# A change to a kernel

A Trainium2 kernel in Tile. Each change is traced through the code before it is run; then its result is given, and at the end why.

## The kernel

This version passes the check below. Lines that stand in the diff are not repeated here, as marked.

~~~python
# ... lines 1 to 4 stand in the diff
from concourse.bass import ds
from concourse.masks import make_identity
from concourse._compat import with_exitstack
F32 = mybir.dt.float32
I32 = mybir.dt.int32
AF = mybir.ActivationFunctionType
ALU = mybir.AluOpType
AX = mybir.AxisListType
PSUM = bass.MemoryType.PSUM
DRAM = bass.MemoryType.DRAM
P = 128
D = 128
GT = 8
GE = GT * P
W = 128
# ... lines 20 to 26 stand in the diff
    tc: tile.TileContext,
    n_edges: int,
    x: bass.AP,
# ... lines 30 to 35 stand in the diff
    we1: bass.AP,
    be1: bass.AP,
    we2: bass.AP,
    be2: bass.AP,
    wn1: bass.AP,
    bn1: bass.AP,
    wn2: bass.AP,
    bn2: bass.AP,
    out: bass.AP,
):
    nc = tc.nc
    N = x.shape[0]
    EF = ef_t.shape[0]
    NT = src_t.shape[1]
# ... lines 50 to 330 stand in the diff
    from concourse.bass_utils import run_bass_kernel_spmd
    a = {k: np.asarray(v) for k, v in inputs.items()}
    n_edges = a["src"].shape[0]
    pad = -n_edges % GE
    def by_tile(v, fill):
        return np.pad(v, (0, pad), constant_values=fill).reshape(-1, P).T
    arrays = {
        "x": a["x"],
# ... lines 339 to 344 stand in the diff
        "we1": a["L1_gnn_We1"],
        "be1": a["L1_gnn_be1"].reshape(-1, 1),
        "we2": a["L1_gnn_We2"],
        "be2": a["L1_gnn_be2"].reshape(1, -1),
        "wn1": a["L1_gnn_Wn1"],
        "bn1": a["L1_gnn_bn1"].reshape(-1, 1),
        "wn2": a["L1_gnn_Wn2"],
        "bn2": a["L1_gnn_bn2"].reshape(1, -1),
    }
    arrays = {f"in_{k}": np.ascontiguousarray(v) for k, v in arrays.items()}
    nc = bacc.Bacc("TRN2", target_bir_lowering=False, num_devices=1)
    args = [
        nc.dram_tensor(k, v.shape, mybir.dt.from_np(v.dtype), kind="ExternalInput").ap()
        for k, v in arrays.items()
    ]
    args.append(nc.dram_tensor("out_x", a["x"].shape, F32, kind="ExternalOutput").ap())
    with tile.TileContext(nc) as tc:
        kernel_body(tc, n_edges, *args)
    r = run_bass_kernel_spmd(nc, [arrays], core_ids=[0])
    return r.results[0]["out_x"]
~~~

## The check

Each version is built for the chip and then run in the instruction-level simulator with its race detector on. The run must end, and the outputs must be finite and agree with the reference within bounds. A version can fail by a data race, a semaphore race, a deadlock, NaN or inf, wrong values, a read of memory that it has not written, or a refusal by the build. The simulator fills memory that was never written with NaN and refuses most reads of bytes that still belong to an earlier tile. Tile gives a tile its slot at its first write; tiles of one tag take their slots in the order in which the code first writes them, while other ready work may be reordered; a deadlock over slots is found when the kernel is built.

## Change 1, to the kernel above

~~~diff
--- before.py
+++ after.py
@@ -1,4 +1,4 @@
-from contextlib import ExitStack, nullcontext
+from contextlib import ExitStack
 import concourse.bass as bass
 import concourse.tile as tile
 from concourse import mybir
@@ -20,7 +20,32 @@
 WG = 512
 GL = 4
 NB = 4
+HB = 6
+OB = 3
+EB = 2
+SLACK = 3 * GE // 2
 EPS = 1e-5
+def batches_of(n_nodes):
+    batches = []
+    n0 = 0
+    while n0 < n_nodes:
+        nt = min(NB, (n_nodes - n0) // P)
+        rows = P if nt else n_nodes - n0
+        nt = max(nt, 1)
+        batches.append((n0, rows, nt))
+        n0 += rows * nt
+    return batches
+def last_groups(n_nodes, n_edges):
+    ng = -(-n_edges // GE)
+    ends = [n0 + rows * nt for n0, rows, nt in batches_of(n_nodes)]
+    return [min(ng - 1, -(-(end * n_edges // n_nodes + SLACK) // GE)) for end in ends]
+def starts_needed(n_nodes, n_edges):
+    ng = -(-n_edges // GE)
+    need = [0] * ng
+    for (n0, rows, nt), e in zip(batches_of(n_nodes), last_groups(n_nodes, n_edges)):
+        for g in range(e + 1, ng):
+            need[g] = n0 + rows * nt
+    return need
 @with_exitstack
 def kernel_body(
     ctx: ExitStack,
@@ -30,6 +55,7 @@
     src_t: bass.AP,
     dst_t: bass.AP,
     ef_t: bass.AP,
+    need: bass.AP,
     w_rel_t: bass.AP,
     w_root_t: bass.AP,
     b_rel: bass.AP,
@@ -50,281 +76,556 @@
     NG = NT // GT
     NW = -(-N // WG)
     assert NG <= 512 and N + W <= NW * WG
-    batches = []
-    n0 = 0
-    while n0 < N:
-        nt = min(NB, (N - n0) // P)
-        rows = P if nt else N - n0
-        nt = max(nt, 1)
-        batches.append((n0, rows, nt))
-        n0 += rows * nt
-    const = ctx.enter_context(tc.tile_pool(name="const", bufs=1))
-    state = ctx.enter_context(tc.tile_pool(name="state", bufs=1))
-    dram = ctx.enter_context(tc.tile_pool(name="dram", bufs=1, space=DRAM))
-    h0_d = dram.tile([N, D], F32, name="h0_d")
-    h1_d = dram.tile([N, D], F32, name="h1_d")
-    agg = state.tile([P, NW * WG], F32, name="agg")
-    keep = state.tile([P, -(-N // P), D], F32, name="keep")
-    src_sb = const.tile([P, NT], I32, name="src_sb")
-    nc.sync.dma_start(out=src_sb, in_=src_t)
-    def load(ap, name):
-        t = const.tile(list(ap.shape), F32, name=name)
-        nc.scalar.dma_start(out=t, in_=ap)
-        return t
-    w_root_sb = load(w_root_t, "w_root_sb")
-    w_rel_sb = load(w_rel_t, "w_rel_sb")
-    we1_sb, we2_sb = load(we1, "we1_sb"), load(we2, "we2_sb")
-    wn1_sb, wn2_sb = load(wn1, "wn1_sb"), load(wn2, "wn2_sb")
-    be1_sb, bn1_sb = load(be1, "be1_sb"), load(bn1, "bn1_sb")
-    def load_rows(ap, name):
-        t = const.tile([P, D], F32, name=name)
-        nc.scalar.dma_start(out=t, in_=ap.to_broadcast([P, D]))
-        return t
-    b_rel_sb = load_rows(b_rel, "b_rel_sb")
-    be2_sb = load_rows(be2, "be2_sb")
-    bn2_sb = load_rows(bn2, "bn2_sb")
-    ident = const.tile([P, P], F32, name="ident")
-    make_identity(nc, ident)
-    eps = const.tile([P, 1], F32, name="eps")
-    nc.vector.memset(eps, EPS)
-    ones_c = const.tile([P, 1], F32, name="ones_c")
-    nc.vector.memset(ones_c, 1.0)
-    ones_r = const.tile([1, P], F32, name="ones_r")
-    nc.vector.memset(ones_r, 1.0)
-    iota = const.tile([P, WG], F32, name="iota")
-    nc.gpsimd.iota(
-        iota, pattern=[[1, WG]], base=0, channel_multiplier=0,
-        allow_small_or_imprecise_dtypes=True,
-    )
-    nc.vector.memset(agg, 0.0)
-    base_i = const.tile([1, NG], I32, name="base_i")
-    rel = const.tile([P, NG, GT], F32, name="rel")
-    rest = const.tile([P, NG, GT], F32, name="rest")
-    n_rest = const.tile([1, NG], I32, name="n_rest")
-    any_rest = const.tile([1, 1], I32, name="any_rest")
-    with (
-        tc.tile_pool(name="setup", bufs=1) as sp,
-        tc.tile_pool(name="setup_ps", bufs=1, space=PSUM) as pp,
-    ):
-        dst_i = sp.tile([P, NG, GT], I32, name="dst_i")
-        nc.sync.dma_start(out=dst_i, in_=dst_t.rearrange("p (g t) -> p g t", t=GT))
-        dst_f = sp.tile([P, NG, GT], F32, name="dst_f")
-        nc.vector.tensor_copy(dst_f, dst_i)
-        nc.vector.tensor_copy(base_i, dst_i[0:1, :, 0])
-        base_f = sp.tile([1, NG], F32, name="base_f")
-        nc.vector.tensor_copy(base_f, dst_i[0:1, :, 0])
-        base_ps = pp.tile([P, NG], F32, name="base_ps")
-        nc.tensor.matmul(base_ps, ones_r, base_f, start=True, stop=True)
-        base_b = sp.tile([P, NG], F32, name="base_b")
-        nc.vector.tensor_copy(base_b, base_ps)
-        nc.vector.tensor_sub(rel, dst_f, base_b.unsqueeze(2).to_broadcast([P, NG, GT]))
-        inside = sp.tile([P, NG, GT], F32, name="inside")
-        nc.vector.tensor_scalar(inside, rel, 0.0, None, op0=ALU.is_ge)
-        nc.vector.scalar_tensor_tensor(inside, rel, float(W), inside, op0=ALU.is_lt, op1=ALU.mult)
-        gone = sp.tile([P, NG, GT], F32, name="gone")
-        nc.vector.scalar_tensor_tensor(gone, dst_f, 1.0, inside, op0=ALU.add, op1=ALU.mult)
-        nc.vector.tensor_sub(rest, dst_f, gone)
-        left = sp.tile([P, NG, GT], F32, name="left")
-        nc.vector.tensor_scalar(left, rest, 0.0, None, op0=ALU.is_ge)
-        count = sp.tile([P, NG], F32, name="count")
-        nc.vector.tensor_reduce(count, left, AX.X, ALU.add)
-        count_ps = pp.tile([1, NG], F32, name="count_ps")
-        nc.tensor.matmul(count_ps, ones_c, count, start=True, stop=True)
-        nc.vector.tensor_copy(n_rest, count_ps)
-        total = sp.tile([1, 1], F32, name="total")
-        nc.vector.tensor_reduce(total, count_ps, AX.X, ALU.add)
-        nc.vector.tensor_copy(any_rest, total)
-    def norm_relu(pool, xt, rows, nt):
-        st = pool.tile([P, NB, 6], F32, name="st")
-        mv = pool.tile([P, NB, 2], F32, name="mv")
-        for t in range(nt):
-            nc.vector.bn_stats(st[:rows, t, :], xt[:rows, t, :])
-            nc.vector.bn_aggr(mv[:rows, t, :], st[:rows, t, :])
-        sd = pool.tile([P, NB], F32, name="sd")
-        nc.scalar.activation(sd[:rows, :nt], mv[:rows, :nt, 1], AF.Sqrt, bias=eps[:rows])
-        rs = pool.tile([P, NB], F32, name="rs")
-        nc.vector.reciprocal(rs[:rows, :nt], sd[:rows, :nt])
-        nm = pool.tile([P, NB], F32, name="nm")
-        nc.vector.scalar_tensor_tensor(
-            nm[:rows, :nt], mv[:rows, :nt, 0], -1.0, rs[:rows, :nt], op0=ALU.mult, op1=ALU.mult
-        )
-        h = pool.tile([P, NB, D], F32, name="h")
-        for t in range(nt):
-            nc.scalar.activation(
-                h[:rows, t, :], xt[:rows, t, :], AF.Relu,
-                bias=nm[:rows, t : t + 1], scale=rs[:rows, t : t + 1],
-            )
-        return h
+    batches = batches_of(N)
+    ready = last_groups(N, n_edges)
+    NBT = len(batches)
     def rows_of(ap, n0, rows, nt):
         return ap[n0 : n0 + rows * nt, :].rearrange("(t p) d -> p t d", p=rows)
     def all_rows(t, rows, nt):
         return t.unsqueeze(1).to_broadcast([P, NB, D])[:rows, :nt, :]
+    const = ctx.enter_context(tc.tile_pool(name="const", bufs=1))
+    dram = ctx.enter_context(tc.tile_pool(name="dram", bufs=1, space=DRAM))
+    def single(shape, name, dtype=F32):
+        return const.tile(shape, dtype, name=name)
+    h0_d = dram.tile([N, D], F32, name="h0_d")
+    h1_d = dram.tile([N, D], F32, name="h1_d")
+    agg = single([P, NW * WG], "agg")
+    keep = single([P, -(-N // P), D], "keep")
+    src_sb = single([P, NT], "src_sb", I32)
+    rel = single([P, NG, GT], "rel")
+    base_i = single([1, NG], "base_i", I32)
+    bad_i = single([1, 1], "bad_i", I32)
+    w_root_sb, w_rel_sb = single([D, D], "w_root_sb"), single([D, D], "w_rel_sb")
+    we1_sb, we2_sb = single([EF, D], "we1_sb"), single([D, D], "we2_sb")
+    wn1_sb, wn2_sb = single([D, D], "wn1_sb"), single([D, D], "wn2_sb")
+    be1_sb, bn1_sb = single([D, 1], "be1_sb"), single([D, 1], "bn1_sb")
+    be2_sb = single([P, D], "be2_sb")
+    b_rel_r, bn2_r = single([1, NB, D], "b_rel_r"), single([1, NB, D], "bn2_r")
+    ident, iota = single([P, P], "ident"), single([P, WG], "iota")
+    eps, ones_c, ones_r = single([P, 1], "eps"), single([P, 1], "ones_c"), single([1, P], "ones_r")
     with (
-        tc.tile_pool(name="n0", bufs=3) as np_,
-        tc.tile_pool(name="n0_ps", bufs=2, space=PSUM) as pp,
+        tc.tile_pool(name="fast", bufs=1) as fp,
+        tc.tile_pool(name="fast_ps", bufs=1, space=PSUM) as pp,
     ):
-        for n0, rows, nt in batches:
-            t0 = n0 // P
-            xt = np_.tile([P, NB, D], F32, name="xt")
-            nc.sync.dma_start(out=xt[:rows, :nt, :], in_=rows_of(x, n0, rows, nt))
-            h = norm_relu(np_, xt, rows, nt)
-            nc.scalar.dma_start(out=rows_of(h0_d, n0, rows, nt), in_=h[:rows, :nt, :])
-            tp = pp.tile([P, NB, P], F32, name="tp")
+        def many(n, shape, name, dtype=F32):
+            return [fp.tile(shape, dtype, name=f"{name}{i}") for i in range(n)]
+        dst_i, = many(1, [P, NG, GT], "dst_i", I32)
+        base_f, need_f, count = (many(1, [1, NG], n)[0] for n in ("base_f", "need_f", "count"))
+        inside_n, = many(1, [P, 1], "inside_n")
+        total, = many(1, [1, 2], "total")
+        hs = many(HB, [P, GT, D], "hs")
+        oh = many(OB, [P, GT, W], "oh")
+        ef = many(EB, [EF, GE], "ef")
+        hid = many(2, [P, NB * P], "hid")
+        st, mv = many(2, [P, NB, 6], "st"), many(2, [P, NB, 2], "mv")
+        sd, rs, nm = many(2, [P, NB], "sd"), many(2, [P, NB], "rs"), many(2, [P, NB], "nm")
+        stn, = many(1, [P, NB, 6], "stn")
+        mvn, = many(1, [P, NB, 2], "mvn")
+        sdn, rsn, nmn = (many(1, [P, NB], n)[0] for n in ("sdn", "rsn", "nmn"))
+        xt = many(3, [P, NB, D], "xt")
+        h0 = many(1, [P, NB, D], "h0")
+        hT = many(3, [P, NB, P], "hT")
+        h1 = many(2, [P, NB, D], "h1")
+        hid2 = many(1, [P, NB * P], "hid2")
+        ot = many(2, [P, NB, D], "ot")
+        io_b, ap0, ap1, b3, b4, b5, b6, b7 = (
+            pp.tile([P, WG], F32, name=f"bank{i}") for i in range(8)
+        )
+        io, ap = io_b[:, :W], [ap0[:, :W], ap1[:, :W]]
+        wp = [b.rearrange("p (t d) -> p t d", d=D) for b in (b3, b4)]
+        tp = b3.rearrange("p (t d) -> p t d", d=P)
+        op = b5.rearrange("p (t d) -> p t d", d=D)
+        hp = [b6, b7]
+        AB, WB = len(ap), len(wp)
+        V, A, T, G, S = nc.vector, nc.scalar, nc.tensor, nc.gpsimd, nc.sync
+        sems, counts, seen, done = {}, {}, {}, {}
+        def inc(ins, sem, by=1):
+            if sem not in sems:
+                sems[sem], counts[sem] = tc.alloc_semaphore(f"s_{sem}"), 0
+            ins.then_inc(sems[sem], by)
+            counts[sem] += by
+            return sem, counts[sem]
+        def at(engine, *needs):
+            best = {}
+            for need_ in needs:
+                if need_ is not None:
+                    best[need_[0]] = max(best.get(need_[0], 0), need_[1])
+            for sem, n in best.items():
+                if n > seen.get((engine.engine, sem), 0):
+                    seen[engine.engine, sem] = n
+                    engine.wait_ge(sems[sem], n)
+        halves = []
+        tiles_of, last = {}, {}
+        for g in range(NG):
+            for c in range(2):
+                n = max(0, min(NB, -(-(n_edges - g * GE) // P) - c * NB))
+                tiles_of[g, c] = n
+                if n:
+                    last[g] = c
+                    halves.append((g, c))
+        place = {k: i for i, k in enumerate(halves)}
+        def fetch(layer, g):
+            for t in range(GT):
+                c = t // NB
+                if t - c * NB >= tiles_of[g, c]:
+                    continue
+                if t == 0:
+                    k = layer * NG + g
+                    at(G, done["src", 0 if g < 8 else 1], done.get(("ap", k - HB)))
+                    if layer:
+                        at(G, done["h1"])
+                ins = G.indirect_dma_start(
+                    out=hs[(layer * NG + g) % HB][:, t, :], out_offset=None,
+                    in_=h1_d if layer else x,
+                    in_offset=bass.IndirectOffsetOnAxis(
+                        ap=src_sb[:, g * GT + t : g * GT + t + 1], axis=0
+                    ),
+                )
+                done["hs", layer, g, c] = inc(ins, f"hs{(layer * NG + g) % HB}_{c}", 16)
+        def rows_in(layer, g):
+            return hs[(layer * NG + g) % HB]
+        def compare(layer, g):
+            n = tiles_of[g, 0] + tiles_of[g, 1]
+            k = layer * NG + g
+            at(V, done.get(("ap", k - OB)), done["rel"])
+            ins = V.tensor_tensor(
+                oh[k % OB][:, :n, :],
+                io.unsqueeze(1).to_broadcast([P, n, W]),
+                rel[:, g, :n].unsqueeze(2).to_broadcast([P, n, W]),
+                ALU.is_equal,
+            )
+            done["oh", k] = inc(ins, "dve")
+        def stats(layer, xr, n, rows, st_, mv_, sd_, free):
+            at(V, *free)
+            for t in range(n):
+                ins = V.bn_stats(st_[:rows, t, :], xr[:rows, t, :])
+            at(V, inc(ins, "dve"))
+            for t in range(n):
+                ins = V.bn_aggr(mv_[:rows, t, :], st_[:rows, t, :])
+            at(A, inc(ins, "dve"))
+            ins = A.activation(sd_[:rows, :n], mv_[:rows, :n, 1], AF.Sqrt, bias=eps[:rows])
+            return inc(ins, "act")
+        def scales(n, rows, mv_, sd_, rs_, nm_, deviations):
+            at(V, deviations)
+            ins = V.reciprocal(rs_[:rows, :n], sd_[:rows, :n])
+            at(V, inc(ins, "dve"))
+            ins = V.scalar_tensor_tensor(
+                nm_[:rows, :n], mv_[:rows, :n, 0], -1.0, rs_[:rows, :n], op0=ALU.mult, op1=ALU.mult
+            )
+            return inc(ins, "dve")
+        def normalized(h, xr, n, rows, rs_, nm_):
+            for t in range(n):
+                ins = A.activation(
+                    h[:rows, t, :], xr[:rows, t, :], AF.Relu,
+                    bias=nm_[:rows, t : t + 1], scale=rs_[:rows, t : t + 1],
+                )
+            return inc(ins, "act")
+        def norm_a(i):
+            g, c = halves[i]
+            xr = rows_in(0, g)[:, c * NB : (c + 1) * NB, :]
+            b = i % 2
+            done["sd", i] = stats(
+                0, xr, tiles_of[g, c], P, st[b], mv[b], sd[b],
+                (done["hs", 0, g, c], done.get(("h", i - 2))),
+            )
+        def norm_b(i):
+            g, c = halves[i]
+            xr = rows_in(0, g)[:, c * NB : (c + 1) * NB, :]
+            b, n = i % 2, tiles_of[g, c]
+            at(A, scales(n, P, mv[b], sd[b], rs[b], nm[b], done["sd", i]))
+            done["h", i] = normalized(xr, xr, n, P, rs[b], nm[b])
+        def load(g):
+            n = (tiles_of[g, 0] + tiles_of[g, 1]) * P
+            if g >= EB:
+                at(S, done["hp", place[g - EB, last[g - EB]]])
+            ins = S.dma_start(out=ef[g % EB][:, :n], in_=ef_t[:, g * GE : g * GE + n])
+            done["ef", g] = inc(ins, f"ef{g % EB}", 16)
+        def hidden(i):
+            g, c = halves[i]
+            n = tiles_of[g, c] * P
+            at(T, done["ef", g], done.get(("hid", i - 2)), done["const"])
+            ins = T.matmul(
+                hp[i % 2][:, :n], we1_sb, ef[g % EB][:, c * NB * P : c * NB * P + n],
+                start=True, stop=True,
+            )
+            done["hp", i] = inc(ins, "pe")
+            at(A, done["hp", i], done.get(("wp", i - 2)))
+            ins = A.activation(hid[i % 2][:, :n], hp[i % 2][:, :n], AF.Silu, bias=be1_sb)
+            done["hid", i] = inc(ins, "act")
+            if c == last[g] and g + EB < NG:
+                load(g + EB)
+        def weigh(i):
+            g, c = halves[i]
+            n = tiles_of[g, c]
+            at(T, done["hid", i], done.get(("msg", i - WB)), done["hT free"])
+            for t in range(n):
+                ins = T.matmul(
+                    wp[i % WB][:, t, :], hid[i % 2][:, t * P : (t + 1) * P], we2_sb,
+                    start=True, stop=True,
+                )
+            done["wp", i] = inc(ins, "pe")
+            w = wp[i % WB][:, :n, :]
+            h = rows_in(1, g)[:, c * NB : c * NB + n, :]
+            at(V, done["wp", i])
+            ins = V.tensor_add(w, w, all_rows(be2_sb, P, n))
+            at(V, inc(ins, "dve"), done["hs", 1, g, c])
+            done["msg", i] = inc(V.tensor_mul(h, w, h), "dve")
+        def scatter(layer, i):
+            g, c = halves[i]
+            k = layer * NG + g
+            at(T, done["msg", i] if layer else done["h", i], done["oh", k], done.get(("add", k - AB)))
+            for t in range(tiles_of[g, c]):
+                ins = T.matmul(
+                    ap[k % AB], rows_in(layer, g)[:, c * NB + t, :], oh[k % OB][:, c * NB + t, :],
+                    start=(c == 0 and t == 0), stop=(c == last[g] and t == tiles_of[g, c] - 1),
+                )
+            if c == last[g]:
+                done["ap", k] = inc(ins, "pe")
+        firsts = {}
+        def add(layer, g):
+            k = layer * NG + g
+            if g % GL == 0:
+                _, firsts[k // 1] = nc.values_load_multi_w_load_instructions(
+                    base_i[0:1, g : min(g + GL, NG)],
+                    engines=[mybir.EngineType.DVE], min_val=0, max_val=N - 1,
+                )
+            at(V, done["ap", k], done.get(("add", k - 1)), done["agg"])
+            window = agg[:, ds(firsts[k - g % GL][g % GL], W)]
+            done["add", k] = inc(V.tensor_add(window, window, ap[k % AB]), "dve")
+        def node_load(b):
+            n0, rows, nt = batches[b]
+            at(S, done.get(("x1", b - 3)))
+            ins = S.dma_start(out=xt[b % 3][:rows, :nt, :], in_=rows_of(x, n0, rows, nt))
+            done["xt", b] = inc(ins, f"xt{b % 3}", 16)
+        def node_root(b):
+            n0, rows, nt = batches[b]
+            xr = xt[b % 3]
+            dev = stats(0, xr, nt, rows, stn, mvn, sdn, (done["xt", b], done.get("nodes act")))
+            at(A, scales(nt, rows, mvn, sdn, rsn, nmn, dev), done.get(("tp", b - 1)))
+            at(T, normalized(h0[0], xr, nt, rows, rsn, nmn), done.get(("hT", b - 1)), done["ident"])
             for t in range(nt):
-                nc.tensor.transpose(tp[:, t, :rows], h[:rows, t, :], ident[:rows, :rows])
-            hT = np_.tile([P, NB, P], F32, name="hT")
-            nc.scalar.copy(hT[:, :nt, :rows], tp[:, :nt, :rows])
-            rp = pp.tile([P, NB, D], F32, name="rp")
-            for t in range(nt):
-                nc.tensor.matmul(rp[:rows, t, :], hT[:, t, :rows], w_root_sb, start=True, stop=True)
-            nc.vector.tensor_add(
-                xt[:rows, :nt, :], xt[:rows, :nt, :], all_rows(b_rel_sb, rows, nt)
-            )
-            nc.vector.tensor_add(
-                keep[:rows, t0 : t0 + nt, :], rp[:rows, :nt, :], xt[:rows, :nt, :]
-            )
-    def gather(hs, h_d, idx, tiles):
-        for t in range(tiles):
-            nc.gpsimd.indirect_dma_start(
-                out=hs[:, t, :], out_offset=None, in_=h_d,
-                in_offset=bass.IndirectOffsetOnAxis(ap=idx[:, t : t + 1], axis=0),
-            )
-    def weigh(pool, pp, hs, ef, tiles):
-        msg = pool.tile([P, GT, D], F32, name="msg")
-        for c in range(0, tiles, NB):
-            n = min(NB, tiles - c)
-            hp = pp.tile([P, NB * P], F32, name="hp")
-            nc.tensor.matmul(
-                hp[:, : n * P], we1_sb, ef[:, c * P : (c + n) * P], start=True, stop=True
-            )
-            hid = pool.tile([P, NB * P], F32, name="hid")
-            nc.scalar.activation(hid[:, : n * P], hp[:, : n * P], AF.Silu, bias=be1_sb)
-            wp = pp.tile([P, NB, D], F32, name="wp")
-            for t in range(n):
-                nc.tensor.matmul(
-                    wp[:, t, :], hid[:, t * P : (t + 1) * P], we2_sb, start=True, stop=True
-                )
-            nc.vector.tensor_add(msg[:, c : c + n, :], wp[:, :n, :], all_rows(be2_sb, P, n))
-            nc.vector.tensor_mul(
-                msg[:, c : c + n, :], msg[:, c : c + n, :], hs[:, c : c + n, :]
-            )
-        return msg
-    def edges(h_d, weighted, tag):
-        with (
-            tc.tile_pool(name=f"e{tag}", bufs=3) as ep,
-            tc.tile_pool(name=f"e{tag}_ps", bufs=2, space=PSUM) as pp,
-        ):
-            added = {}
-            for g in range(NG):
-                if g % GL == 0:
-                    with tc.issue_after(added[g - GL]) if g else nullcontext():
-                        _, firsts = nc.values_load_multi_w_load_instructions(
-                            base_i[0:1, g : min(g + GL, NG)],
-                            engines=[mybir.EngineType.DVE], min_val=0, max_val=N - 1,
-                        )
-                tiles = min(GT, -(-(n_edges - g * GE) // P))
-                hs = ep.tile([P, GT, D], F32, name="hs", bufs=4)
-                gather(hs, h_d, src_sb[:, g * GT : (g + 1) * GT], tiles)
-                if weighted:
-                    ef = ep.tile([EF, GE], F32, name="ef")
-                    nc.sync.dma_start(
-                        out=ef[:, : tiles * P], in_=ef_t[:, g * GE : g * GE + tiles * P]
-                    )
-                oh = ep.tile([P, GT, W], F32, name="oh", bufs=2)
-                nc.vector.tensor_tensor(
-                    oh[:, :tiles, :],
-                    iota[:, :W].unsqueeze(1).to_broadcast([P, tiles, W]),
-                    rel[:, g, :tiles].unsqueeze(2).to_broadcast([P, tiles, W]),
-                    ALU.is_equal,
-                )
-                msg = weigh(ep, pp, hs, ef, tiles) if weighted else hs
-                ap = pp.tile([P, W], F32, name="ap")
-                for t in range(tiles):
-                    nc.tensor.matmul(
-                        ap, msg[:, t, :], oh[:, t, :], start=(t == 0), stop=(t == tiles - 1)
-                    )
-                window = agg[:, ds(firsts[g % GL], W)]
-                added[g] = nc.vector.tensor_add(window, window, ap).ins
-        with (
-            tc.tile_pool(name=f"r{tag}", bufs=1) as ep,
-            tc.tile_pool(name=f"r{tag}_ps", bufs=2, space=PSUM) as pp,
-        ):
-            some = nc.values_load(any_rest[0:1, 0:1], min_val=0, max_val=NT * P)
-            with tc.If(some > 0):
-                with tc.For_i(0, NG, 1) as g:
-                    n = nc.values_load(n_rest[0:1, ds(g, 1)], min_val=0, max_val=GE)
-                    with tc.If(n > 0):
-                        idx = ep.tile([P, GT], I32, name="idx")
-                        nc.sync.dma_start(out=idx, in_=src_t[:, ds(g * GT, GT)])
-                        far = ep.tile([P, GT], F32, name="far")
-                        nc.vector.tensor_copy(
-                            far, rest.rearrange("p g t -> p (g t)")[:, ds(g * GT, GT)]
-                        )
-                        hs = ep.tile([P, GT, D], F32, name="hs")
-                        gather(hs, h_d, idx, GT)
-                        msg = hs
-                        if weighted:
-                            ef = ep.tile([EF, GE], F32, name="ef")
-                            nc.sync.dma_start(out=ef, in_=ef_t[:, ds(g * GE, GE)])
-                            msg = weigh(ep, pp, hs, ef, GT)
-                        for w in range(NW):
-                            off = ep.tile([P, GT], F32, name="off", bufs=2)
-                            nc.vector.tensor_scalar_add(off, far, float(-w * WG))
-                            oh = ep.tile([P, GT, WG], F32, name="oh")
-                            nc.vector.tensor_tensor(
-                                oh,
-                                iota.unsqueeze(1).to_broadcast([P, GT, WG]),
-                                off.unsqueeze(2).to_broadcast([P, GT, WG]),
-                                ALU.is_equal,
-                            )
-                            ap = pp.tile([P, WG], F32, name="ap")
-                            for t in range(GT):
-                                nc.tensor.matmul(
-                                    ap, msg[:, t, :], oh[:, t, :],
-                                    start=(t == 0), stop=(t == GT - 1),
-                                )
-                            nc.vector.tensor_add(
-                                agg[:, w * WG : (w + 1) * WG], agg[:, w * WG : (w + 1) * WG], ap
-                            )
-    edges(h0_d, False, 0)
-    with (
-        tc.tile_pool(name="n1", bufs=3) as np_,
-        tc.tile_pool(name="n1_ps", bufs=2, space=PSUM) as pp,
-    ):
-        for n0, rows, nt in batches:
-            t0 = n0 // P
-            op = pp.tile([P, NB, D], F32, name="op")
+                ins = T.transpose(tp[:, t, :rows], h0[0][:rows, t, :], ident[:rows, :rows])
+            done["tp", b] = inc(ins, "pe")
+            at(A, done["tp", b], done.get(("op", b - 3)))
+            done["hT", b] = inc(A.copy(hT[b % 3][:, :nt, :rows], tp[:, :nt, :rows]), "act")
+            done["nodes act"] = done["hT", b]
+        def node_sum(b):
+            n0, rows, nt = batches[b]
+            at(T, done["hT", b], done["add", ready[b]], done.get(("keep", b - 1)), done["const"], done["ones"])
+            T.matmul(
+                op[:rows, :nt, :], ones_r[:, :rows], b_rel_r[:, :nt, :], start=True, stop=False
+            )
             for t in range(nt):
                 s = n0 + t * rows
-                nc.tensor.matmul(op[:rows, t, :], agg[:, s : s + rows], w_rel_sb, start=True, stop=True)
-            kt = keep[:rows, t0 : t0 + nt, :]
-            nc.vector.tensor_add(kt, op[:rows, :nt, :], kt)
-            h = norm_relu(np_, keep[:, t0 : t0 + nt, :], rows, nt)
-            nc.sync.dma_start(out=rows_of(h1_d, n0, rows, nt), in_=h[:rows, :nt, :])
-            nc.vector.tensor_add(kt, kt, h[:rows, :nt, :])
-            nc.vector.tensor_add(kt, kt, all_rows(bn2_sb, rows, nt))
-            nc.vector.memset(agg[:, n0 : n0 + rows * nt], 0.0)
-    edges(h1_d, True, 1)
+                T.matmul(op[:rows, t, :], agg[:, s : s + rows], w_rel_sb, start=False, stop=False)
+                ins = T.matmul(
+                    op[:rows, t, :], hT[b % 3][:, t, :rows], w_root_sb, start=False, stop=(t == nt - 1)
+                )
+            done["op", b] = inc(ins, "pe")
+            at(V, done["op", b])
+            o = op[:rows, :nt, :]
+            ins = V.tensor_add(o, o, xt[b % 3][:rows, :nt, :])
+            done["x1", b] = inc(ins, "dve")
+            done["dev", b] = stats(
+                0, op, nt, rows, stn, mvn, sdn, (done["x1", b], done.get("nodes act"))
+            )
+            ins = V.memset(agg[:, n0 : n0 + rows * nt], 0.0)
+            done["agg"] = inc(ins, "dve")
+        def node_norm(b):
+            n0, rows, nt = batches[b]
+            at(A, scales(nt, rows, mvn, sdn, rsn, nmn, done["dev", b]), done.get(("h1 out", b - 2)),
+               done.get(("keep", b - 2)))
+            done["h1", b] = normalized(h1[b % 2], op, nt, rows, rsn, nmn)
+            done["nodes act"] = done["h1", b]
+            at(S, done["h1", b])
+            ins = S.dma_start(out=rows_of(h1_d, n0, rows, nt), in_=h1[b % 2][:rows, :nt, :])
+            done["h1"] = done["h1 out", b] = inc(ins, "h1out", 16)
+        def node_keep(b):
+            n0, rows, nt = batches[b]
+            t0 = n0 // P
+            at(V, done["h1", b])
+            ins = V.tensor_add(keep[:rows, t0 : t0 + nt, :], op[:rows, :nt, :], h1[b % 2][:rows, :nt, :])
+            done["keep", b] = inc(ins, "dve")
+        def node_hidden(b):
+            n0, rows, nt = batches[b]
+            m = rows * nt
+            at(T, done["add", NG + ready[b]], done.get(("ot", b - 1)), done["keep", NBT - 1])
+            ins = T.matmul(b5[:, :m], wn1_sb, agg[:, n0 : n0 + m], start=True, stop=True)
+            at(A, inc(ins, "pe"), done.get(("out mm", b - 1)))
+            ins = A.activation(hid2[0][:, :m], b5[:, :m], AF.Silu, bias=bn1_sb)
+            done["hid2", b] = inc(ins, "act")
+        def node_out(b):
+            n0, rows, nt = batches[b]
+            t0 = n0 // P
+            at(T, done["hid2", b])
+            T.matmul(op[:rows, :nt, :], ones_r[:, :rows], bn2_r[:, :nt, :], start=True, stop=False)
+            for t in range(nt):
+                ins = T.matmul(
+                    op[:rows, t, :], hid2[0][:, t * rows : (t + 1) * rows], wn2_sb,
+                    start=False, stop=(t == nt - 1),
+                )
+            done["out mm", b] = inc(ins, "pe")
+            at(V, done["out mm", b], done.get(("out", b - 2)))
+            o = ot[b % 2][:rows, :nt, :]
+            ins = V.tensor_add(o, op[:rows, :nt, :], keep[:rows, t0 : t0 + nt, :])
+            done["ot", b] = inc(ins, "dve")
+            at(S, done["ot", b])
+            done["out", b] = inc(S.dma_start(out=rows_of(out, n0, rows, nt), in_=o), f"out{b % 2}", 16)
+        with tc.tile_critical():
+            first = min(8, NG) * GT
+            done["src", 0] = inc(S.dma_start(out=src_sb[:, :first], in_=src_t[:, :first]), "src0", 16)
+            ins = S.dma_start(out=dst_i, in_=dst_t.rearrange("p (g t) -> p g t", t=GT))
+            done["dst"] = inc(ins, "dst", 16)
+            if first < NT:
+                ins = S.dma_start(out=src_sb[:, first:], in_=src_t[:, first:])
+            done["src", 1] = inc(ins, "src1", 16) if first < NT else done["src", 0]
+            done["need"] = inc(S.dma_start(out=need_f, in_=need), "need", 16)
+            for t, ap_ in (
+                (w_root_sb, w_root_t), (w_rel_sb, w_rel_t), (we1_sb, we1), (we2_sb, we2),
+                (wn1_sb, wn1), (wn2_sb, wn2), (be1_sb, be1), (bn1_sb, bn1),
+                (be2_sb, be2.to_broadcast([P, D])),
+                (b_rel_r, b_rel.unsqueeze(1).to_broadcast([1, NB, D])),
+                (bn2_r, bn2.unsqueeze(1).to_broadcast([1, NB, D])),
+            ):
+                done["const"] = inc(A.dma_start(out=t, in_=ap_), "const", 16)
+            ins = G.iota(
+                iota, pattern=[[1, WG]], base=0, channel_multiplier=0,
+                allow_small_or_imprecise_dtypes=True,
+            )
+            done["iota"] = inc(ins, "pool")
+            at(G, inc(G.memset(ident, 0.0), "pool"))
+            ins = G.affine_select(
+                out=ident, in_=ident, compare_op=ALU.not_equal, fill=1.0, base=0,
+                pattern=[[-1, P]], channel_multiplier=1,
+            )
+            done["ident"] = inc(ins, "pool")
+            V.memset(eps, EPS)
+            V.memset(ones_c, 1.0)
+            done["ones"] = inc(V.memset(ones_r, 1.0), "dve")
+            at(A, done["ones"])
+            at(V, done["iota"])
+            V.tensor_copy(io, iota[:, :W])
+            at(V, done["dst"])
+            V.tensor_copy(base_i, dst_i[0:1, :, 0])
+            ins = V.tensor_copy(base_f, dst_i[0:1, :, 0])
+            at(T, inc(ins, "dve"), done["ones"])
+            ins = T.matmul(b4[:, :NG], ones_r, base_f, start=True, stop=True)
+            base_ps = inc(ins, "pe")
+            at(V, base_ps)
+            ins = V.tensor_sub(rel, dst_i, b4[:, :NG].unsqueeze(2).to_broadcast([P, NG, GT]))
+            done["rel"] = inc(ins, "dve")
+            done["agg"] = inc(V.memset(agg, 0.0), "dve")
+            def check_a():
+                room = keep.rearrange("p t d -> p (t d)")[:, : NT].rearrange("p (g t) -> p g t", t=GT)
+                at(V, done["rel"], done["need"])
+                ins = V.tensor_scalar(room, rel, 0.0, None, op0=ALU.is_ge)
+                at(V, inc(ins, "dve"))
+                ins = V.scalar_tensor_tensor(room, rel, float(W), room, op0=ALU.is_lt, op1=ALU.mult)
+                at(V, inc(ins, "dve"))
+                V.tensor_reduce(inside_n, room, AX.XY, ALU.add)
+                ins = V.tensor_tensor(count, base_f, need_f, ALU.is_lt)
+                at(V, inc(ins, "dve"))
+                ins = V.tensor_reduce(total[:, 1:2], count, AX.X, ALU.add)
+                at(T, inc(ins, "dve"))
+                ins = T.matmul(b4[0:1, :1], ones_c, inside_n, start=True, stop=True)
+                done["inside"] = inc(ins, "pe")
+            def check_b():
+                at(V, done["inside"])
+                ins = V.tensor_scalar(total[:, 0:1], b4[0:1, :1], -1.0, float(n_edges), op0=ALU.mult, op1=ALU.add)
+                at(V, inc(ins, "dve"))
+                ins = V.tensor_add(total[:, 0:1], total[:, 0:1], total[:, 1:2])
+                at(V, inc(ins, "dve"))
+                done["hT free"] = inc(V.tensor_copy(bad_i, total[:, 0:1]), "dve")
+            beside = {0: {}, 1: {}}
+            def plan(layer, i, what):
+                beside[layer].setdefault(min(max(i, 0), len(halves)), []).append(what)
+            plan(0, 4, check_a)
+            plan(0, 6, check_b)
+            before = len(halves)
+            roots = []
+            for b in reversed(range(NBT)):
+                before = min(2 * ready[b] - 4, before - 4)
+                roots.append((b, before))
+            for b, i in reversed(roots):
+                plan(0, i - 6, lambda b=b: node_load(b))
+                plan(0, i, lambda b=b: node_root(b))
+            for b in range(NBT):
+                i = place.get((ready[b] + 1, 0), len(halves)) + 1
+                plan(0, i, lambda b=b: node_sum(b))
+                plan(0, i + 1, lambda b=b: node_norm(b))
+                plan(0, i + 2, lambda b=b: node_keep(b))
+                plan(1, i, lambda b=b: node_hidden(b))
+                plan(1, i + 1, lambda b=b: node_out(b))
+            for layer in range(2):
+                k = layer * NG
+                for g in range(min(HB, NG)):
+                    fetch(layer, g)
+                for g in range(min(OB - 1, NG)):
+                    compare(layer, g)
+                if layer:
+                    for i in range(min(3, len(halves))):
+                        hidden(i)
+                        if i < 2:
+                            weigh(i)
+                for i, (g, c) in enumerate(halves):
+                    if not layer:
+                        norm_a(i)
+                    if c == 0 and g + OB - 1 < NG:
+                        compare(layer, g + OB - 1)
+                    if c == (0 if not layer else last[g]) and g:
+                        add(layer, g - 1)
+                    if not layer:
+                        norm_b(i)
+                    elif i + 3 < len(halves):
+                        hidden(i + 3)
+                    scatter(layer, i)
+                    if layer and i + 2 < len(halves):
+                        weigh(i + 2)
+                    if c == last[g] and g + HB < NG:
+                        fetch(layer, g + HB)
+                    for what in beside[layer].get(i, ()):
+                        what()
+                    if not layer and i == len(halves) - 8:
+                        for g_ in range(min(EB, NG)):
+                            load(g_)
+                add(layer, NG - 1)
+                for what in beside[layer].get(len(halves), ()):
+                    what()
+            for b in range(max(0, NBT - 2), NBT):
+                at(S, done["out", b])
     with (
-        tc.tile_pool(name="n2", bufs=3) as np_,
-        tc.tile_pool(name="n2_ps", bufs=2, space=PSUM) as pp,
+        tc.tile_pool(name="slow", bufs=1) as sp,
+        tc.tile_pool(name="slow_ps", bufs=1, space=PSUM) as pp,
     ):
-        for n0, rows, nt in batches:
-            t0, m = n0 // P, rows * nt
-            hp = pp.tile([P, NB * P], F32, name="hp")
-            nc.tensor.matmul(hp[:, :m], wn1_sb, agg[:, n0 : n0 + m], start=True, stop=True)
-            hid = np_.tile([P, NB * P], F32, name="hid")
-            nc.scalar.activation(hid[:, :m], hp[:, :m], AF.Silu, bias=bn1_sb)
-            op = pp.tile([P, NB, D], F32, name="op")
+        def norm_relu(xt, rows, nt):
+            st = sp.tile([P, NB, 6], F32, name="st")
+            mv = sp.tile([P, NB, 2], F32, name="mv")
             for t in range(nt):
+                nc.vector.bn_stats(st[:rows, t, :], xt[:rows, t, :])
+                nc.vector.bn_aggr(mv[:rows, t, :], st[:rows, t, :])
+            sd = sp.tile([P, NB], F32, name="sd")
+            nc.scalar.activation(sd[:rows, :nt], mv[:rows, :nt, 1], AF.Sqrt, bias=eps[:rows])
+            rs = sp.tile([P, NB], F32, name="rs")
+            nc.vector.reciprocal(rs[:rows, :nt], sd[:rows, :nt])
+            nm = sp.tile([P, NB], F32, name="nm")
+            nc.vector.scalar_tensor_tensor(
+                nm[:rows, :nt], mv[:rows, :nt, 0], -1.0, rs[:rows, :nt], op0=ALU.mult, op1=ALU.mult
+            )
+            h = sp.tile([P, NB, D], F32, name="h")
+            for t in range(nt):
+                nc.scalar.activation(
+                    h[:rows, t, :], xt[:rows, t, :], AF.Relu,
+                    bias=nm[:rows, t : t + 1], scale=rs[:rows, t : t + 1],
+                )
+            return h
+        def all_edges(h_d, weighted):
+            nc.vector.memset(agg, 0.0)
+            with tc.For_i(0, NG, 1) as g:
+                idx = sp.tile([P, GT], I32, name="idx")
+                nc.sync.dma_start(out=idx, in_=src_t[:, ds(g * GT, GT)])
+                to_i = sp.tile([P, GT], I32, name="to_i")
+                nc.sync.dma_start(out=to_i, in_=dst_t[:, ds(g * GT, GT)])
+                to = sp.tile([P, GT], F32, name="to")
+                nc.vector.tensor_copy(to, to_i)
+                hs = sp.tile([P, GT, D], F32, name="hs")
+                for t in range(GT):
+                    nc.gpsimd.indirect_dma_start(
+                        out=hs[:, t, :], out_offset=None, in_=h_d,
+                        in_offset=bass.IndirectOffsetOnAxis(ap=idx[:, t : t + 1], axis=0),
+                    )
+                if weighted:
+                    ef = sp.tile([EF, GE], F32, name="ef")
+                    nc.sync.dma_start(out=ef, in_=ef_t[:, ds(g * GE, GE)])
+                    for c in range(0, GT, NB):
+                        hp = pp.tile([P, NB * P], F32, name="hp")
+                        nc.tensor.matmul(
+                            hp, we1_sb, ef[:, c * P : (c + NB) * P], start=True, stop=True
+                        )
+                        hid = sp.tile([P, NB * P], F32, name="hid")
+                        nc.scalar.activation(hid, hp, AF.Silu, bias=be1_sb)
+                        wp = pp.tile([P, NB, D], F32, name="wp")
+                        for t in range(NB):
+                            nc.tensor.matmul(
+                                wp[:, t, :], hid[:, t * P : (t + 1) * P], we2_sb,
+                                start=True, stop=True,
+                            )
+                        msg = sp.tile([P, NB, D], F32, name="msg")
+                        nc.vector.tensor_add(msg, wp, all_rows(be2_sb, P, NB))
+                        nc.vector.tensor_mul(hs[:, c : c + NB, :], msg, hs[:, c : c + NB, :])
+                for w in range(NW):
+                    off = sp.tile([P, GT], F32, name="off")
+                    nc.vector.tensor_scalar_add(off, to, float(-w * WG))
+                    oh = sp.tile([P, GT, WG], F32, name="oh")
+                    nc.vector.tensor_tensor(
+                        oh,
+                        iota.unsqueeze(1).to_broadcast([P, GT, WG]),
+                        off.unsqueeze(2).to_broadcast([P, GT, WG]),
+                        ALU.is_equal,
+                    )
+                    ap = pp.tile([P, WG], F32, name="ap")
+                    for t in range(GT):
+                        nc.tensor.matmul(
+                            ap, hs[:, t, :], oh[:, t, :], start=(t == 0), stop=(t == GT - 1)
+                        )
+                    part = agg[:, w * WG : (w + 1) * WG]
+                    nc.vector.tensor_add(part, part, ap)
+        bad = nc.values_load(bad_i[0:1, 0:1], min_val=0, max_val=NT * P + NG)
+        with tc.If(bad > 0):
+            for n0, rows, nt in batches:
+                xt = sp.tile([P, NB, D], F32, name="xt")
+                nc.sync.dma_start(out=xt[:rows, :nt, :], in_=rows_of(x, n0, rows, nt))
+                h = norm_relu(xt, rows, nt)
+                nc.sync.dma_start(out=rows_of(h0_d, n0, rows, nt), in_=h[:rows, :nt, :])
+                tp = pp.tile([P, NB, P], F32, name="tp")
+                for t in range(nt):
+                    nc.tensor.transpose(tp[:, t, :rows], h[:rows, t, :], ident[:rows, :rows])
+                hT = sp.tile([P, NB, P], F32, name="hT")
+                nc.scalar.copy(hT[:, :nt, :rows], tp[:, :nt, :rows])
+                rp = pp.tile([P, NB, D], F32, name="rp")
                 nc.tensor.matmul(
-                    op[:rows, t, :], hid[:, t * rows : (t + 1) * rows], wn2_sb, start=True, stop=True
-                )
-            ot = np_.tile([P, NB, D], F32, name="ot")
-            nc.vector.tensor_add(
-                ot[:rows, :nt, :], op[:rows, :nt, :], keep[:rows, t0 : t0 + nt, :]
-            )
-            nc.sync.dma_start(out=rows_of(out, n0, rows, nt), in_=ot[:rows, :nt, :])
+                    rp[:rows, :nt, :], ones_r[:, :rows], b_rel_r[:, :nt, :], start=True, stop=False
+                )
+                for t in range(nt):
+                    nc.tensor.matmul(
+                        rp[:rows, t, :], hT[:, t, :rows], w_root_sb, start=False, stop=(t == nt - 1)
+                    )
+                nc.vector.tensor_add(
+                    keep[:rows, n0 // P : n0 // P + nt, :], rp[:rows, :nt, :], xt[:rows, :nt, :]
+                )
+            all_edges(h0_d, False)
+            for n0, rows, nt in batches:
+                op = pp.tile([P, NB, D], F32, name="op")
+                for t in range(nt):
+                    s = n0 + t * rows
+                    nc.tensor.matmul(
+                        op[:rows, t, :], agg[:, s : s + rows], w_rel_sb, start=True, stop=True
+                    )
+                kt = keep[:rows, n0 // P : n0 // P + nt, :]
+                nc.vector.tensor_add(kt, op[:rows, :nt, :], kt)
+                h = norm_relu(keep[:, n0 // P : n0 // P + nt, :], rows, nt)
+                nc.sync.dma_start(out=rows_of(h1_d, n0, rows, nt), in_=h[:rows, :nt, :])
+                nc.vector.tensor_add(kt, kt, h[:rows, :nt, :])
+            all_edges(h1_d, True)
+            for n0, rows, nt in batches:
+                m = rows * nt
+                hp = pp.tile([P, NB * P], F32, name="hp")
+                nc.tensor.matmul(hp[:, :m], wn1_sb, agg[:, n0 : n0 + m], start=True, stop=True)
+                hid = sp.tile([P, NB * P], F32, name="hid")
+                nc.scalar.activation(hid[:, :m], hp[:, :m], AF.Silu, bias=bn1_sb)
+                op = pp.tile([P, NB, D], F32, name="op")
+                nc.tensor.matmul(
+                    op[:rows, :nt, :], ones_r[:, :rows], bn2_r[:, :nt, :], start=True, stop=False
+                )
+                for t in range(nt):
+                    nc.tensor.matmul(
+                        op[:rows, t, :], hid[:, t * rows : (t + 1) * rows], wn2_sb,
+                        start=False, stop=(t == nt - 1),
+                    )
+                ot = sp.tile([P, NB, D], F32, name="ot")
+                nc.vector.tensor_add(
+                    ot[:rows, :nt, :], op[:rows, :nt, :], keep[:rows, n0 // P : n0 // P + nt, :]
+                )
+                nc.sync.dma_start(out=rows_of(out, n0, rows, nt), in_=ot[:rows, :nt, :])
 def kernel(**inputs):
     import numpy as np
     import concourse.bacc as bacc
@@ -339,6 +640,7 @@
         "src_t": by_tile(a["src"], 0),
         "dst_t": by_tile(a["dst"], -1),
         "ef_t": np.pad(a["edge_attr_50"].T, ((0, 0), (0, pad))),
+        "need": np.array([starts_needed(a["x"].shape[0], n_edges)], np.float32),
         "w_rel_t": a["L0_gnn_W_rel"].T,
         "w_root_t": a["L0_gnn_W_root"].T,
         "b_rel": a["L0_gnn_b_rel"].reshape(1, -1),
~~~

### Trace

1. Hunks in order.
 - The import drops `nullcontext`, and no printed line uses it afterwards.
 - New constants `HB`, `OB`, `EB`, `SLACK` and three host helpers appear.
 - `need` becomes an argument after `ef_t`.
 - The body becomes one `tile_critical` with hand-made semaphores, eight PSUM banks `bank0` to `bank7`, and slots `hs` 6, `oh` 3, `ef` 2, `xt` 3, `hT` 3, `h1` 2, `ot` 2.
 - A slow path runs under `tc.If(bad > 0)`.
 - The host adds `need` between `ef_t` and `w_rel_t`, which matches the argument order.

2. Space. `hs` takes 6 x 4096 = 24576 bytes a partition, `oh` 12288, `ef` 8192, and `xt`, `h0`, `hT`, `h1`, `hid`, `hid2`, `ot` together 14 x 2048 = 28672. PSUM uses 8 banks, then 6 in the slow pool (`hp`, `wp`, `ap`, `tp`, `rp`, `op`) after the first pool closes. `agg` and `keep` grow with N and were there before.

3. Setup. `base_i` is copied, then `base_f` increments `dve`. T waits for it, and V waits for `base_ps` before any register load of `base_i`. `eps` precedes the `ones` increment that A waits on. `ident` has a wait between memset and `affine_select`. The `const` semaphore collects 11 DMAs, and each use waits for the full 176, so the order of completion does not matter there.

4. Is `room` a clash with `keep`? `check_a` runs at half 4 on V, and `node_keep` writes the bytes later on V, after waits on chains that follow V's work. Bank 4 is read for `rel` before T rewrites it, because T waits for V's later count. `weigh` waits on `done["hT free"]`, set by the last V instruction of `check_b`. `weigh(0)` into bank 3 waits on `hid` 0, an `act` count later than every `hT` copy that read `tp`.

5. Layer 0 trips. Trip 0: V waits for `hs0_0` at 64 (four gathers), and stats, sd, scales and in-place Relu each carry a wait. Trip 2 reuses `st[0]` after `h` 0. `compare(g + 2)` waits for `ap` g-1, whose scatter was emitted one group earlier. `scatter` of group g waits for `add` g-2, emitted during g-1. `fetch(g + 6)` waits for `ap` g. No cycle appears. Each `hs` semaphore gets a new round only after the old waits passed, since `ap` depends on them.

6. Layer 1 trips. The prologue emits hidden 0, weigh 0, hidden 1, weigh 1, hidden 2, and hidden 2's wait on `wp` 0 already exists. At half i, `hidden(i + 3)` needs `wp` i+1, emitted at i-1. The `ef` reload waits for `hp` of the old group. The last trip leaves `add(1, NG-1)` and the remaining node steps. `fetch(1, g)` waits for the full `h1out` count, so `h1_d` is complete.

7. Accumulation in bank 5. `T.matmul(op..., ones_r, b_rel_r..., start=True)` covers all nt x D columns and rows, and then every matmul has `start=False`. `node_sum(b)` waits for `keep` b-1 and `node_hidden(b)` for `ot` b-1, so the bank is free each time.

8. Are `mvn` and `sdn` safe between `node_sum(b)` and `node_norm(b)`? For full groups the sum is planned at half 2*ready+3 and the norm at 2*ready+4. Roots are planned first and sit on even halves such as 2*ready[b']-4. If `ready[b']` = `ready[b]`+4, a `node_root` lands in the same list ahead of the norm. Its `stats` then overwrites `mvn` before `scales` reads it, with no wait on that use. Whether this happens depends on N and the edge count, which are not printed. It stays a conditional fault.

9. Do the `done.get` waits exist when emitted? Where the `before - 4` term does not bite, `node_load(b)` is planned at 2*ready[b]-10 and needs `x1` b-3, set at 2*ready[b-3]+3. A difference of 7 groups over three batches suffices, and again the sizes decide.

10. DMA semaphores with two transfers in flight. `xt` uses `f"xt{b % 3}"`, `ef` uses `f"ef{g % EB}"`, `out` uses `f"out{b % 2}"`: one per slot. The h1 store is different: `done["h1"] = done["h1 out", b] = inc(ins, "h1out", 16)`, one semaphore for both `h1` slots. Counts by hand: store 0 brings 16, store 1 brings 32, store 2 brings 48.

11. `node_norm(2)` has A wait on `("h1 out", 0)`, that is `h1out >= 16`, before writing `h1[0]`. S issued store 1 after only `at(S, done["h1", 1])`, and no S wait names store 0. Could store 1 already be in flight when A waits? Likely: it was issued in `node_norm(1)`, earlier in program order, and A's wait asks only for 16. If so, some +1 steps of store 1 can stand in for missing steps of store 0.

12. Does queue order close it? "DMA: Bandwidth & Descriptors" in the Trainium skill says completion is not FIFO per issuing engine, and that two DMAs in flight on one semaphore can pass an intermediate wait early. It asks for one semaphore per in-flight slot. The other waits in `node_norm`, `done["keep", b-2]` and the `scales` count, order V's read of `h1[0]`. No S wait on `h1out` exists anywhere. So the suspicion stands for any run with three or more batches, meaning N above 1024 or so.

13. Legality of new operands. G touches only SBUF and DRAM, V takes at most one PSUM tensor input in each printed instruction, and matmul outputs stay within one bank. The slow path is built but skipped if the starts fit `need`. Its index arithmetic uses padded arrays that cover `NT`.

14. Weighing. The main pipeline's waits close. The `h1out` wait can likely be met by increments of two unordered stores in every schedule that has a third batch, and a detector that orders by happens-before should report it. The stats overlap of step 8 would be a data race, but only for certain sizes. Forecast: a semaphore race on `h1out`. The doubt is whether the simulator counts stores of one queue as ordered, and how many batches N gives.

Verdict before the run: it fails with a semaphore race (chance of passing: 42 in 100).

### Result

The version failed with a semaphore race.

~~~text
SemaphoreRace: Activation (I-19455) waits for semaphore $122 s_h1out >= 368, which can be met by SP (I-18834) (incremented it to 368) and also by SP (I-19433) (incremented it to 384): on hardware the wait may pass after either.
~~~

## Trying a fix

Steps 10 to 12 found this fault. `s_h1out` at 368 is 23 times 16, store 22, which Activation awaits in `node_norm(24)`; SP's 384 is store 23, already issued. Each `h1` slot needs its own semaphore, and `fetch` must then await both final counts.

~~~diff
--- before.py
+++ after.py
@@ -174,5 +174,5 @@
                     at(G, done["src", 0 if g < 8 else 1], done.get(("ap", k - HB)))
                     if layer:
-                        at(G, done["h1"])
+                        at(G, *(done.get(("h1 out", b)) for b in range(NBT - 2, NBT)))
                 ins = G.indirect_dma_start(
                     out=hs[(layer * NG + g) % HB][:, t, :], out_offset=None,
@@ -340,5 +340,5 @@
             at(S, done["h1", b])
             ins = S.dma_start(out=rows_of(h1_d, n0, rows, nt), in_=h1[b % 2][:rows, :nt, :])
-            done["h1"] = done["h1 out", b] = inc(ins, "h1out", 16)
+            done["h1 out", b] = inc(ins, f"h1out{b % 2}", 16)
         def node_keep(b):
             n0, rows, nt = batches[b]
~~~

Store b+2 is issued only after Activation has waited for store b on the same semaphore, so no uncounted increment can meet that wait. Pool's two waits ask for the final counts and together cover every store of `h1_d`. The patch costs one more semaphore and no memory. The remaining risk is a fault hidden so far, such as the overlap on `mvn` in step 8, which depends on sizes not printed; a pass is more likely. Chance of passing: 77 in 100.

The patched version passed the check.

The run confirms that the report is gone and that the check finds no second fault at the tested sizes; the patched version was not run on a chip. The patch cures the fault and gives up no overlap between stores. "Needs its own semaphore" is too strong: an SP wait on the earlier store would also serve. No run tested the `fetch` hunk alone, and steps 8 and 9 stay open at other sizes.

## Why change 1 failed

An increment that a wait does not count is safe when it is ordered after that wait or after the increments that the wait counted; the later store's was ordered after neither. The Trainium skill's "DMA: Bandwidth & Descriptors" gives the reason: engines finish independently. Before the change, Tile generated the semaphores for these stores.

By that page a chip could be harmed: Activation may overwrite `h1[0]` while an earlier store still reads it, putting wrong rows in `h1_d` (not run).

The trace in hindsight. The forecast was right. Steps 10 to 12 decided it, though the wait reported is batch 24's and not the batch 2 wait that they trace, and step 12's "N above 1024 or so" is wrong: `batches_of` gives three batches for 700 nodes already (512, 128 and 60 rows). Step 13 names only half of the condition for skipping the slow path: `bad_i` adds the starts below `need` to the edges that fall outside their group's window (`n_edges` minus the sum of `inside_n`), so both must be zero. This does not touch the fault. Step 14's "in every schedule that has a third batch" is too wide: the message names only batch 24's wait, not batch 2's 16; why the earlier waits were not reported is not shown. The result settles the doubts about detection and batch count: being on one queue did not order the two reported stores, and there are at least 25 batches. Steps 8 and 9 rested on unprinted sizes. Their lines stand unchanged in the patched version, so neither overlap tripped the check at the test's sizes; other sizes are not run.

To carry over. When hand-made waits count several DMA transfers on one semaphore, check for each wait whether a transfer that it does not count can be issued before it has passed. If one can, and nothing orders it after the completion of the transfers that the wait counts, either make its issuer wait for those transfers first, or give each slot its own semaphore and make the final reader wait on all of them.
